# A change to a kernel

A Trainium2 kernel in raw Bass. Each change is traced through the code before it is run; then its result is given, and at the end why.

## The inputs

From the reference program:

~~~python
kernel_name = 'mk_decoder_preln_d1_seqx_r2_27ced6'
~~~

The reference program's inputs, by name, type and shape:

~~~text
x: float32 [4, 1024, 1024]
ctx_1024: float32 [4, 1024, 512]
L0_attn_Wq: float32 [1024, 1024]
L0_attn_Wk: float32 [1024, 1024]
L0_attn_Wv: float32 [1024, 1024]
L0_attn_Wo: float32 [1024, 1024]
L0_xattn_Wq: float32 [128, 512]
L0_xattn_bq: float32 [128]
L0_xattn_Wk: float32 [128, 512]
L0_xattn_bk: float32 [128]
L0_ffn_gate_weight: float32 [64, 1024]
L0_ffn_gate_up_proj: float32 [64, 768, 1024]
L0_ffn_down_proj: float32 [64, 1024, 384]
L0_ffn_similarity: float32 [64, 64]
~~~

## The kernel

This version passes the check below. Parts that the changes do not touch are left out, as marked.

~~~python
from contextlib import ExitStack
import numpy as np
import concourse.bass as bass
from concourse import mybir
F32 = mybir.dt.float32
F32R = mybir.dt.float32r
BF16 = mybir.dt.bfloat16
I32 = mybir.dt.int32
U32 = mybir.dt.uint32
ALU = mybir.AluOpType
ACT = mybir.ActivationFunctionType
AX = mybir.AxisListType
P = 128
B, S, H = 4, 1024, 1024
NH, HD = 16, 64
HB = H // P
TB = S // P
NP = NH // 2
C, D = 512, 128
CB = C // P
E, TOPK, SELK, F = 64, 8, 4, 384
FB = F // P
BANK = 512
GQ = BANK // P
EPS = 1e-5
MASKED = -1e30
class Memory:
    def __init__(self, nc, scope):
        self.nc, self.scope = nc, scope
    def sb(self, name, shape, dt=F32):
        return self.scope.enter_context(self.nc.sbuf_tensor(name, shape, dt))
    def ps(self, name, shape, dt=F32):
        return self.scope.enter_context(self.nc.psum_tensor(name, shape, dt))
    def sem(self, name):
        return self.scope.enter_context(self.nc.semaphore(name))
def raw(ap):
    return ap.bitcast(F32)
def stand_alone(eng, passed):
    eng.sem_inc(passed, 1)
def constants(nc, m):
    ident = m.sb("ident", [P, P])
    ident16 = m.sb("ident16", [P, P], BF16)
    mask16 = m.sb("mask16", [P, P], BF16)
    half = m.sb("minus_half", [P, TB])
    made = m.sem("const_made")
    passed = m.sem("passed")
    with nc.Block() as block:
        @block.gpsimd
        def _(pool):
            pool.memset(ident[:, :], 0.0).then_inc(made, 1)
            pool.memset(ident16[:, :], 0.0).then_inc(made, 1)
            pool.memset(mask16[:, :], 0.0).then_inc(made, 1)
            pool.memset(half[:, :], -0.5).then_inc(made, 1)
            pool.wait_ge(made, 4)
            for t in (ident, ident16):
                pool.affine_select(out=t[:, :], in_=t[:, :], compare_op=ALU.not_equal, fill=1.0,
                                   base=0, pattern=[[-1, P]], channel_multiplier=1).then_inc(made, 1)
            pool.affine_select(out=mask16[:, :], in_=mask16[:, :], compare_op=ALU.is_ge, fill=MASKED,
                               base=0, pattern=[[-1, P]], channel_multiplier=1).then_inc(made, 1)
            pool.wait_ge(made, 7)
    return ident, ident16, mask16, half, passed
def self_attention(nc, const, x, wqkv, cos, sin, attn_out):
    ident, ident16, mask16, half, passed = const
    W = 3 * P
    UNITS = [(h, g) for h in range(2) for g in range(S // BANK)]
    NU = len(UNITS)
    KB = [GQ * (g + 1) for _, g in UNITS]
    STEPS = [(u, kb) for u in range(NU) for kb in range(KB[u])]
    NS = len(STEPS)
# ... lines 70 to 84 stand in the diff
            order.append(("probs", s))
            if s % PER == 1 and (s < PER or not last):
                order.append(("qk", s // PER))
        return {key: i for i, key in enumerate(order)}
    with ExitStack() as scope:
        m = Memory(nc, scope)
        stats = m.sb("ln1_stats", [P, TB, 2, 6])
        mean_var = m.sb("ln1_mean_var", [P, TB, 2])
        rstd = m.sb("ln1_rstd", [P, TB])
        xt_hi = m.sb("xt_hi", [P, HB, S], F32R)
        xt_lo = m.sb("xt_lo", [P, HB, S], F32R)
        w_raw = m.sb("w_raw", [P, SLOTS, W])
        w_hi = m.sb("w_hi", [P, HB, W], F32R)
        w_lo = m.sb("w_lo", [P, HB, W], F32R)
        cos_sb = m.sb("cos_sb", [P, TB, 2, HD // 2])
        sin_sb = m.sb("sin_sb", [P, TB, 2, HD])
        r_cos = m.sb("r_cos", [P, 4, HD])
        r_sin = m.sb("r_sin", [P, 4, HD])
        rotated = m.sb("rotated", [P, 4, 2, HD])
        qk_hi = [m.sb(f"qk_hi{i}", [P, 4, S], F32R) for i in range(2)]
        q_lo = [m.sb(f"q_lo{i}", [P, 2, S], F32R) for i in range(2)]
        v = [m.sb(f"v{i}", [P, TB, 2, 2, HD], F32R) for i in range(2)]
        neg_max = m.sb("neg_max", [P, NQ])
        row_sum = m.sb("row_sum", [P, NQ])
        inv_sum = m.sb("inv_sum", [P, NQ])
        probs = [m.sb(f"probs{g}", [P, GQ, BANK * (g + 1)]) for g in range(S // BANK)]
        x_tile = probs[1][:, 0:2, :]
        pt_hi = m.sb("pt_hi", [P, 2, BANK], F32R)
        pt_lo = m.sb("pt_lo", [P, 2, BANK], F32R)
        out_t = m.sb("out_t", [P, 2, BANK])
        ps_s = m.ps("ps_s", [P, 2, 2 * BANK])
        ps_t = m.ps("ps_t", [P, 2, BANK])
        ps_o = m.ps("ps_o", [P, BANK])
        ps_qkv = m.ps("ps_qkv", [P, BANK])
        x_in = [m.sem(f"x_in{i}") for i in range(2)]
        w_in = [m.sem(f"w_in{i}") for i in range(SLOTS)]
        tab_in = m.sem("tab_in")
        ln_step, ln_eps, ln_rstd = m.sem("ln_step"), m.sem("ln_eps"), m.sem("ln_rstd")
        xn_ok, xt_ok, xt_hi_ok, xt_lo_ok = (m.sem(n) for n in ("xn_ok", "xt_ok", "xt_hi_ok", "xt_lo_ok"))
        w_hi_ok, w_lo_ok, w_early = m.sem("w_hi_ok"), m.sem("w_lo_ok"), m.sem("w_early")
        qkv_ok, qkv_read = m.sem("qkv_ok"), m.sem("qkv_read")
        v_hi_ok, rot_step, rot_ok = m.sem("v_hi_ok"), m.sem("rot_step"), m.sem("rot_ok")
        tile_ok, tile_hi_ok, tile_lo_ok = m.sem("tile_ok"), m.sem("tile_hi_ok"), m.sem("tile_lo_ok")
        s_ok, max_ok, exp_ok = m.sem("s_ok"), m.sem("max_ok"), m.sem("exp_ok")
        inv_ok, norm_ok, pv_ok = m.sem("inv_ok"), m.sem("norm_ok"), m.sem("pv_ok")
        o_half, o_ok, o_out = m.sem("o_half"), m.sem("o_ok"), [m.sem(f"o_out{i}") for i in range(2)]
        def first_tile(j):
            return j * NT + TB - 1
        def for_pairs(eng, ln, prologue, attention, drain):
            with eng.Fori(0, B) as b:
                ln(b)
                j = b * NP
                prologue(b, j)
                attention(j, 0, True, False)
                with eng.Fori(0, (NP - 2) // 2) as two:
                    attention(j + two * 2 + 1, 1, False, False)
                    attention(j + two * 2 + 2, 0, False, False)
                attention(j + (NP - 1), 1, False, True)
                drain(j + (NP - 1))
        block = scope.enter_context(nc.Block())
        @block.sync
        def _(sp):
            def load_w(pair, k):
                sp.dma_start(w_raw[:, k % SLOTS, :], wqkv[pair, k * P:(k + 1) * P, :]).then_inc(w_in[k % SLOTS], 16)
            def rest_and_next(j, pair, next_pair):
                for k in range(SLOTS, HB):
                    sp.wait_ge(w_lo_ok, j * HB + k - SLOTS + 1)
                    load_w(pair, k)
                for k in range(SLOTS):
                    sp.wait_ge(w_lo_ok, j * HB + k + SLOTS + 1)
                    load_w(next_pair, k)
            sp.dma_start(cos_sb[:, :, :, :], cos.rearrange("(t p) a d -> p t a d", p=P)).then_inc(tab_in, 16)
            sp.dma_start(sin_sb[:, :, :, :], sin.rearrange("(t p) a d -> p t a d", p=P)).then_inc(tab_in, 16)
            for k in range(SLOTS):
                load_w(0, k)
            with sp.Fori(0, B) as b:
                for t in range(TB):
                    if t < 2:
                        sp.wait_ge(tile_ok, b * NP * NT)
                    else:
                        sp.wait_ge(xt_ok, b * TB + t - 1)
                    sp.dma_start(x_tile[:, t % 2, :], x[b, t * P:(t + 1) * P, :]).then_inc(x_in[t % 2], 16)
                with sp.Fori(0, NP - 1) as pair:
                    rest_and_next(b * NP + pair, pair, pair + 1)
                rest_and_next(b * NP + (NP - 1), NP - 1, 0)
            for k in range(SLOTS):
                sp.wait_ge(w_in[k], 16 * (2 * B * NP + 1))
        @block.gpsimd
        def _(pool):
            def rest_of_w(j, k):
# ... lines 175 to 182 stand in the diff
                    pool.tensor_scalar(rstd[:, t:t + 1], mean_var[:, t, 1:2], EPS, 1.0, ALU.add, ALU.mult).then_inc(ln_eps, 1)
                    pool.wait_ge(ln_eps, b * TB + t + 1)
                    pool.tensor_tensor(rstd[:, t:t + 1], rstd[:, t:t + 1], half[:, 0:1], ALU.pow).then_inc(ln_rstd, 1)
# ... lines 186 to 216 stand in the diff
                    store(b, NP - 1, u)
            for i in range(2):
                pool.wait_ge(o_out[i], 16 * B * NP * NU // 2)
        @block.tensor
        def _(pe):
            def ln(b):
                pe.wait_ge(exp_ok, b * NP * NQ)
                for t in range(TB):
                    pe.wait_ge(xn_ok, b * TB + t + 1)
                    if t >= 2:
                        pe.wait_ge(xt_lo_ok, b * TB + t - 1)
                    for k in range(HB):
                        mm = pe.transpose(ps_s[:, t % 2, k * P:(k + 1) * P], x_tile[:, t % 2, k * P:(k + 1) * P], ident[:, :])
                    mm.then_inc(xt_ok, 1)
            def qkv(j, t, part, out):
                for n in part:
                    k, term = divmod(n, 3)
                    if t == 0 and term == 0:
                        pe.wait_ge(w_lo_ok, j * HB + k + 1)
# ... lines 236 to 242 stand in the diff
            def turn_qk(j, t, start, at):
                pe.wait_ge(rot_ok, j * TB + t + 1)
                pe.wait_ge(tile_lo_ok, start + (at - 1 if at >= 2 else 0))
                for r in range(4):
                    mm = pe.transpose(ps_t[:, at % 2, r * P:(r + 1) * P], rotated[:, r, :, :].rearrange("p a d -> p (a d)"), ident[:, :])
                mm.then_inc(tile_ok, 1)
            def scores(j, slot, u, i):
                h, g = UNITS[u]
                n = GQ * u + i
                qb = GQ * g + i
                keys = P * (qb + 1)
                for c in range(0, keys, BANK):
                    w = max(min(BANK, keys - c), 2 * P)
                    out = ps_s[:, n % 2, c:c + w]
                    pe.matmul(out, qk_hi[slot][:, h, qb * P:(qb + 1) * P], qk_hi[slot][:, 2 + h, c:c + w],
                              start=True, stop=False, skip_group_check=True)
                    pe.matmul(out, q_lo[slot][:, h, qb * P:(qb + 1) * P], qk_hi[slot][:, 2 + h, c:c + w],
                              start=False, stop=True, skip_group_check=True)
                mm = pe.matmul(ps_s[:, n % 2, qb * P:(qb + 1) * P], ident16[:, :], mask16[:, :],
                               start=False, stop=True, skip_group_check=True)
                mm.then_inc(s_ok, 1)
            def prologue(b, j):
                pe.wait_ge(xt_lo_ok, b * TB + TB)
                stand_alone(pe, passed)
                pe.wait_ge(qkv_read, j * TB)
                for t in range(TB):
                    if t >= 2:
                        pe.wait_ge(qkv_read, j * TB + t - 1)
# ... lines 271 to 282 stand in the diff
                pe.wait_ge(tile_lo_ok, tile)
                if kb == 0:
                    pe.wait_ge(o_ok, j * NU + u)
                off = P * max(0, kb - GQ * g)
                both = v[slot][:, kb, h, :, :].rearrange("p a d -> p (a d)")
                pe.matmul(ps_o[:, off:], both, pt_hi[:, s % 2, off:], start=(kb == 0), stop=False, skip_group_check=True)
                pe.matmul(ps_o[:, off:], both, pt_lo[:, s % 2, off:], start=False, stop=True,
                          skip_group_check=True).then_inc(pv_ok, 1)
            def attention(j, slot, first, last):
                tiles = tile_order(last)
                for s, (u, kb) in enumerate(STEPS):
                    h, g = UNITS[u]
                    group, place = divmod(s, PER)
                    if kb == 0:
                        pe.wait_ge(norm_ok, j * NQ + GQ * (u + 1))
                    at = tiles["probs", s]
                    pe.wait_ge(tile_lo_ok, first_tile(j) + (at - 1))
# ... lines 300 to 317 stand in the diff
                        weigh_values(j - 1, 1 - slot, NS - 1, first_tile(j))
                    if not last:
                        if place == 0:
                            pe.wait_ge(qkv_read, j * TB + TB + group)
                        qkv(j + 1, group, PARTS[place], ps_qkv[:, 0:W])
                    if place == 1 and group == 0:
                        turn_qk(j, TB - 1, j * NT, TB - 1 + tiles["qk", 0])
                    elif place == 1 and not last:
                        turn_qk(j + 1, group - 1, j * NT, TB - 1 + tiles["qk", group])
            def drain(j):
                weigh_values(j, 1, NS - 1, (j + 1) * NT)
            for_pairs(pe, ln, prologue, attention, drain)
        @block.scalar
        def _(act):
            def split_w(j, k):
                act.wait_ge(w_in[k % SLOTS], 16 * (j * 2 + k // SLOTS + 1))
# ... lines 334 to 341 stand in the diff
                                   ps_s[:, t % 2, :].rearrange("p (k c) -> p k c", c=P), ACT.Copy).then_inc(xt_hi_ok, 1)
            def split_v(j, slot, t, bank):
                act.wait_ge(qkv_ok, j * TB + t + 1)
                act.activation(v[slot][:, t, :, 0, :], bank[:, 2 * P:W].rearrange("p (h d) -> p h d", d=HD), ACT.Copy).then_inc(v_hi_ok, 1)
            def split_qk(slot, t, start, at):
                act.wait_ge(tile_ok, start + (at + 1))
                act.activation(qk_hi[slot][:, :, t * P:(t + 1) * P],
                               ps_t[:, at % 2, :].rearrange("p (r c) -> p r c", c=P), ACT.Copy).then_inc(tile_hi_ok, 1)
            def exps(j, u, i):
                h, g = UNITS[u]
                n = GQ * u + i
                act.wait_ge(max_ok, j * NQ + n + 1)
                keys = P * (GQ * g + i + 1)
                act.activation(probs[g][:, i, 0:keys], ps_s[:, n % 2, 0:keys], ACT.Exp,
                               bias=neg_max[:, n:n + 1], accum_out=row_sum[:, n:n + 1]).then_inc(exp_ok, 1)
            def normalise(j, u, i):
                h, g = UNITS[u]
                n = GQ * u + i
                keys = P * (GQ * g + i + 1)
                act.wait_ge(inv_ok, j * NQ + n + 1)
                act.activation(probs[g][:, i, 0:keys], probs[g][:, i, 0:keys], ACT.Copy, scale=inv_sum[:, n:n + 1]).then_inc(norm_ok, 1)
            def lo_summand(j, u):
                h, g = UNITS[u]
                act.wait_ge(pv_ok, j * NS + steps_from(u + 1))
                act.wait_ge(o_out[u % 2], (j * 2 + u // 2) * 16)
# ... lines 367 to 373 stand in the diff
                    split_w(j, k)
                act.wait_ge(s_ok, j * NQ)
                act.wait_ge(pv_ok, j * NS)
                for t in range(TB):
                    split_v(j, 0, t, ps_qkv if t % 2 else ps_s[:, 0, :])
# ... lines 379 to 399 stand in the diff
                        act.wait_ge(pv_ok, j * NS + s - 1)
                    elif not first:
                        act.wait_ge(pv_ok, j * NS - 1)
                    off = P * max(0, kb - GQ * g)
                    act.activation(pt_hi[:, s % 2, off:], ps_t[:, (TB - 1 + at) % 2, off:], ACT.Copy).then_inc(tile_hi_ok, 1)
# ... lines 405 to 440 stand in the diff
        def _(dve):
            dve.wait_ge(tab_in, 32)
            def ln(b):
                def moments(t):
                    dve.wait_ge(x_in[t % 2], (b * (TB // 2) + t // 2) * 16 + 16)
                    for c in range(2):
                        dve.bn_stats(stats[:, t, c, :], x_tile[:, t % 2, c * BANK:(c + 1) * BANK]).then_inc(ln_step, 1)
                    dve.wait_ge(ln_step, (b * TB + t) * 3 + 2)
                    stand_alone(dve, passed)
                    dve.bn_aggr(mean_var[:, t, :], stats[:, t, :, :].rearrange("p a s -> p (a s)")).then_inc(ln_step, 1)
                def normalise(t):
                    dve.wait_ge(ln_rstd, b * TB + t + 1)
                    dve.tensor_scalar(x_tile[:, t % 2, :], x_tile[:, t % 2, :], mean_var[:, t, 0:1], rstd[:, t:t + 1],
                                      ALU.subtract, ALU.mult).then_inc(xn_ok, 1)
                def rest_of_x(t):
                    dve.wait_ge(xt_hi_ok, b * TB + t + 1)
                    dve.tensor_tensor(xt_lo[:, :, t * P:(t + 1) * P],
                                      ps_s[:, t % 2, :].rearrange("p (k c) -> p k c", c=P),
                                      raw(xt_hi[:, :, t * P:(t + 1) * P]), ALU.subtract).then_inc(xt_lo_ok, 1)
                moments(0)
                for t in range(TB):
                    normalise(t)
                    if t >= 1:
                        rest_of_x(t - 1)
                    if t + 1 < TB:
                        moments(t + 1)
                rest_of_x(TB - 1)
            def rotate(j, slot, t, bank, turned):
                n = j * TB + t
                dve.wait_ge(v_hi_ok, n + 1)
                half_d = HD // 2
                qk = bank[:, 0:2 * P].rearrange("p (a h d) -> p a h d", a=2, d=HD)
                s = r_sin[:, :, :].rearrange("p (a h) d -> p a h d", a=2)
                sb_ = sin_sb[:, t, :, :].unsqueeze(2).broadcast_to([P, 2, 2, HD])
                dve.wait_ge(rot_ok, n)
                dve.tensor_tensor(r_cos[:, :, :].rearrange("p (a h) (c d) -> p a (h c) d", a=2, c=2),
                                  bank[:, 0:2 * P].rearrange("p (a h d) -> p a h d", a=2, d=half_d),
                                  cos_sb[:, t, :, :].unsqueeze(2).broadcast_to([P, 2, 4, half_d]), ALU.mult).then_inc(rot_step, 1)
                dve.tensor_tensor(s[:, :, :, 0:half_d], qk[:, :, :, half_d:], sb_[:, :, :, 0:half_d], ALU.mult).then_inc(rot_step, 1)
                dve.tensor_tensor(s[:, :, :, half_d:], qk[:, :, :, 0:half_d], sb_[:, :, :, half_d:], ALU.mult).then_inc(rot_step, 1)
                dve.tensor_tensor(v[slot][:, t, :, 1, :], bank[:, 2 * P:W].rearrange("p (h d) -> p h d", d=HD),
                                  raw(v[slot][:, t, :, 0, :]), ALU.subtract).then_inc(qkv_read, 1)
                dve.wait_ge(rot_step, n * 3 + 3)
                dve.wait_ge(tile_ok, turned)
                dve.tensor_tensor(rotated[:, :, :, :],
                                  r_cos[:, :, :].unsqueeze(2).broadcast_to([P, 4, 2, HD]),
                                  r_sin[:, :, :].unsqueeze(2).broadcast_to([P, 4, 2, HD]), ALU.add).then_inc(rot_ok, 1)
            def rest_of_qk(slot, t, start, at):
                dve.wait_ge(tile_hi_ok, start + (at + 1))
                a = slice(t * P, (t + 1) * P)
                both = ps_t[:, at % 2, :].rearrange("p (r c) -> p r c", c=P)
                dve.tensor_tensor(q_lo[slot][:, :, a], both[:, 0:2, :], raw(qk_hi[slot][:, 0:2, a]), ALU.subtract)
                dve.tensor_tensor(qk_hi[slot][HD:P, 2:4, a], both[HD:P, 2:4, :], raw(qk_hi[slot][HD:P, 2:4, a]),
                                  ALU.subtract).then_inc(tile_lo_ok, 1)
            def maxima(j, u, i):
                h, g = UNITS[u]
                n = GQ * u + i
                dve.wait_ge(s_ok, j * NQ + n + 1)
                keys = P * (GQ * g + i + 1)
                dve.tensor_reduce(neg_max[:, n:n + 1], ps_s[:, n % 2, 0:keys], AX.X, ALU.max, negate=True).then_inc(max_ok, 1)
            def invert(j, u, i):
                n = GQ * u + i
                dve.wait_ge(exp_ok, j * NQ + n + 1)
                stand_alone(dve, passed)
                dve.reciprocal(inv_sum[:, n:n + 1], row_sum[:, n:n + 1]).then_inc(inv_ok, 1)
            def add_parts(j, u):
                h, g = UNITS[u]
                dve.wait_ge(o_half, j * NU + u + 1)
                dve.tensor_tensor(out_t[h * HD:(h + 1) * HD, u % 2, :], ps_o[0:HD, :],
                                  out_t[(1 - h) * HD:(2 - h) * HD, u % 2, :], ALU.add).then_inc(o_ok, 1)
            def prologue(b, j):
                for t in range(TB):
# ... lines 513 to 523 stand in the diff
                for s, (u, kb) in enumerate(STEPS):
                    h, g = UNITS[u]
                    group, place = divmod(s, PER)
                    for args in fresh:
                        invert(*args)
                    fresh = []
                    at = tiles["probs", s]
                    dve.wait_ge(tile_hi_ok, first_tile(j) + (at + 1))
# ... lines 532 to 556 stand in the diff
def mix_features(nc, const, logits, x, attn_out, wo, ctx_t, xw, xbias, gate, rows, out):
    ident, ident16, mask16, half, passed = const
    HALVES = H // BANK
    with ExitStack() as scope:
        m = Memory(nc, scope)
        wo_hi = m.sb("wo_hi", [P, HB, H], F32R)
        wo_lo = m.sb("wo_lo", [P, HB, H], F32R)
        xw_hi = m.sb("xw_hi", [P, CB, 2 * D], F32R)
        xw_lo = m.sb("xw_lo", [P, CB, 2 * D], F32R)
        bias = m.sb("xattn_bias", [P, 2])
        gate_sb = m.sb("gate_sb", [P, HB, E])
        at_hi = m.sb("at_hi", [P, TB, S], F32R)
        at_lo = m.sb("at_lo", [P, TB, S], F32R)
        split = m.sb("split", [P, 4, H], F32R)
        qk = m.sb("xattn_qk", [P, 4, S], F32R)
        stage = m.sb("stage", [P, 2, H])
        work = m.sb("work", [P, 2, H])
        res = m.sb("residual", [P, 2, H])
        x3_t = m.sb("x3_t", [P, HB, P])
        small = m.sb("mix_small", [P, 8, 4])
        stats = m.sb("mix_stats", [P, 2, 2, 6])
        mean_var = m.sb("mix_mean_var", [P, 2, 2])
        rstd = m.sb("mix_rstd", [P, 2])
        ps_a = m.ps("ps_a", [P, H])
        ps_b = m.ps("ps_b", [P, H])
        ps_t2 = m.ps("ps_t2", [P, H])
        ps_r = m.ps("ps_r", [P, 2, BANK])
        ps_e = [ps_a, ps_b]
        zero_ok, zero_out = m.sem("zero_ok"), m.sem("zero_out")
        w_in = [m.sem(f"mix_w_in{i}") for i in range(2)]
        small_in = m.sem("mix_small_in")
        w_hi_ok, w_lo_ok = m.sem("mix_w_hi"), m.sem("mix_w_lo")
        ctx_in, ctx_hi, ctx_lo = m.sem("ctx_in"), m.sem("ctx_hi"), m.sem("ctx_lo")
        proj_ok, proj_hi, proj_lo = m.sem("proj_ok"), m.sem("proj_hi"), m.sem("proj_lo")
        e_ok, emax_ok, eexp_ok, einv_ok, enorm_ok = (m.sem(n) for n in ("e_ok", "emax_ok", "eexp_ok", "einv_ok", "enorm_ok"))
        et_ok, et_hi, et_lo = m.sem("et_ok"), m.sem("et_hi"), m.sem("et_lo")
        ot_in, res_in = [m.sem(f"ot_in{i}") for i in range(2)], [m.sem(f"res_in{i}") for i in range(2)]
        ot_hi, ot_lo = m.sem("ot_hi"), m.sem("ot_lo")
        wo_ok, x1_ok = m.sem("wo_ok"), m.sem("x1_ok")
        ln_step, ln_eps, ln_rstd, ln_ok = (m.sem(n) for n in ("mix_ln_step", "mix_ln_eps", "mix_ln_rstd", "mix_ln_ok"))
        t2_ok, t2_hi, t2_lo = m.sem("t2_ok"), m.sem("t2_hi"), m.sem("t2_lo")
        xm_ok, x2_ok, x2_out, x3_out = m.sem("xm_ok"), m.sem("x2_ok"), m.sem("x2_out"), m.sem("x3_out")
        t3_ok, t3_read, r_ok, r_read = m.sem("t3_ok"), m.sem("t3_read"), m.sem("r_ok"), m.sem("r_read")
        order = [(2, 0)]
        for i in range(TB):
            order += [(2, i + 1)] * (i + 1 < TB) + [(3, i)]
        LN = {what: n for n, what in enumerate(order)}
        block = scope.enter_context(nc.Block())
        @block.sync
        def _(sp):
            sp.wait_ge(zero_ok, 1)
            sp.dma_start(rows[0:P, 0:H], res[:, 0, :]).then_inc(zero_out, 16)
# ... lines 609 to 670 left out
        def _(pe):
            def split_product(out, a_hi, a_lo, w_hi, w_lo, first, last):
                pe.matmul(out, a_hi, w_hi, start=first, stop=False)
                pe.matmul(out, a_hi, w_lo, start=False, stop=False)
                return pe.matmul(out, a_lo, w_hi, start=False, stop=last)
            pe.wait_ge(w_lo_ok, HB + 1)
            pe.wait_ge(small_in, 32)
            with pe.Fori(0, B) as b:
# ... lines 679 to 689 left out
                def energies(i):
# ... lines 691 to 693 left out
                    for c in range(HALVES):
                        n = slice(c * BANK, (c + 1) * BANK)
                        mm = split_product(ps_e[i % 2][:, n], qk[:, 0, a], qk[:, 1, a], qk[:, 2, n], qk[:, 3, n], True, True)
# ... lines 697 to 769 left out
        def _(act):
# ... lines 771 to 775 left out
            with act.Fori(0, B) as b:
                for n in range(2):
# ... lines 778 to 785 left out
                    for w in range(2):
                        act.wait_ge(proj_ok, (b * 2 + n) * 2 + w + 1)
                        act.activation(qk[:, 2 * w, n * BANK:(n + 1) * BANK], ps_r[:, w, :], ACT.Identity,
                                       bias=bias[:, w:w + 1]).then_inc(proj_hi, 1)
                def exps(i):
                    act.wait_ge(emax_ok, b * TB + i + 1)
                    if i >= 2:
                        act.wait_ge(et_ok, b * TB + i - 1)
                    else:
                        act.wait_ge(t3_ok, b * TB)
                        act.wait_ge(x3_out, b * TB * 16)
                    act.activation(work[:, i % 2, :], ps_e[i % 2][:, :], ACT.Exp, bias=small[:, i, 0:1],
                                   accum_out=small[:, i, 1:2]).then_inc(eexp_ok, 1)
# ... lines 799 to 802 left out
                exps(0)
                for i in range(TB):
                    if i + 1 < TB:
                        exps(i + 1)
# ... lines 807 to 840 left out
        def _(dve):
# ... lines 842 to 846 left out
            with dve.Fori(0, B) as b:
                for n in range(2):
# ... lines 849 to 854 left out
                    for w in range(2):
                        dve.wait_ge(proj_hi, (b * 2 + n) * 2 + w + 1)
                        a = slice(n * BANK, (n + 1) * BANK)
                        dve.scalar_tensor_tensor(out=qk[:, 2 * w + 1, a], in0=ps_r[:, w, :], scalar=bias[:, w:w + 1],
                                                 in1=raw(qk[:, 2 * w, a]), op0=ALU.add, op1=ALU.subtract).then_inc(proj_lo, 1)
                def maxima(i):
                    dve.wait_ge(e_ok, b * TB + i + 1)
                    dve.tensor_reduce(small[:, i, 0:1], ps_e[i % 2][:, :], AX.X, ALU.max, negate=True).then_inc(emax_ok, 1)
# ... lines 863 to 872 left out
                maxima(0)
                for i in range(TB):
                    if i + 1 < TB:
                        maxima(i + 1)
# ... lines 877 to 923 left out
def route(nc, const, logits, lo16, hi16, starts, similarity, rows):
    ident, passed = const[0], const[-1]
    N = B * TB
    G = BANK // P
    R = BANK // E
    with ExitStack() as scope:
# ... lines 930 to 935 left out
        first = m.sb("first", [P, N, E])
# ... lines 937 to 957 left out
        blocks = m.sb("blocks", [P, E])
# ... lines 959 to 966 left out
        z_ok, exp_ok, picked_ok, votes_ok = (m.sem(n) for n in ("z_ok", "p_exp_ok", "picked_ok", "votes_ok"))
# ... lines 968 to 995 left out
        def _(act):
            act.wait_ge(z_ok, 1)
            act.activation(prob[:, :, :], prob[:, :, :], ACT.Exp).then_inc(exp_ok, 1)
# ... lines 999 to 1038 left out
        def _(dve):
# ... lines 1040 to 1056 left out
            dve.wait_ge(exp_ok, 1)
# ... lines 1058 to 1067 left out
            after(dve.tensor_tensor(first[:, :, :], experts, each(top_f[:, :, 0], E), ALU.is_equal))
            for k in range(1, SELK):
                after(dve.tensor_tensor(hit[:, :, :], experts, each(top_f[:, :, k], E), ALU.is_equal))
                after(dve.tensor_tensor(first[:, :, :], first[:, :, :], hit[:, :, :], ALU.add))
            after(dve.tensor_tensor(hit[:, :, :], rest[:, :, :], first[:, :, :], ALU.subtract))
            with nc.allow_low_precision(reason="counts up to 32 are exact in bfloat16"):
                dve.tensor_reduce(picked[:, 0, :], first[:, :, :].rearrange("p n e -> p e n"), AX.X, ALU.add)
# ... lines 1075 to 1116 left out
            after(dve.tensor_scalar(blocks[:, :], count[:, :], 1.0, None, ALU.max))
            after(dve.tensor_tensor_scan(ends[:, :], zeros[:, :], blocks[:, :], 0.0, ALU.add, ALU.add))
# ... lines 1119 to 1121 left out
def experts(nc, const, lo16, hi16, starts, w_gu, w_down, rows, out):
    ident, passed = const[0], const[-1]
    N = B * TB
# ... lines 1125 to 1128 left out
    with ExitStack() as scope:
# ... lines 1130 to 1197 left out
        def _(pool):
# ... lines 1199 to 1212 left out
            def body(e, g, first):
# ... lines 1214 to 1229 left out
        def _(pe):
            def split_product(out, a_hi, a_lo, w_hi, w_lo, first, last):
                pe.matmul(out, a_hi, w_hi, start=first, stop=False)
                pe.matmul(out, a_hi, w_lo, start=False, stop=False)
                return pe.matmul(out, a_lo, w_hi, start=False, stop=last)
# ... lines 1235 to 1254 left out
            def body(e, g, first):
                def first_layer(f):
# ... lines 1257 to 1262 left out
                    for k in range(HB):
                        if first and k % 2 == 0:
# ... lines 1265 to 1273 left out
                def second_layer(f):
# ... lines 1275 to 1277 left out
                    for c in range(H // BANK):
                        if first:
# ... lines 1280 to 1286 left out
                if first:
# ... lines 1288 to 1298 left out
        def _(act):
# ... lines 1300 to 1311 left out
            def body(e, g, first):
# ... lines 1313 to 1333 left out
                if first:
                    split("gu", 0)
                finish(g)
                if first:
                    split("gu", 1)
                silu_of(0)
                if first:
# ... lines 1341 to 1343 left out
                if first:
# ... lines 1345 to 1347 left out
                if first:
                    split("dn", 1)
                split_h(2)
                if first:
# ... lines 1352 to 1356 left out
        def _(dve):
# ... lines 1358 to 1402 left out
            def body(e, g, first):
# ... lines 1404 to 1418 left out
                if first:
                    rest_of("gu", 0)
                if first:
                    rest_of("gu", 1)
                multiply(0)
                if first:
# ... lines 1425 to 1427 left out
                if first:
# ... lines 1429 to 1431 left out
                if first:
                    rest_of("dn", 1)
                rest_of_h(2)
                if first:
# ... lines 1436 to 1446 left out
                if first:
# ... lines 1448 to 1459 left out
def host_layout(i):
    i = {n: np.asarray(a) for n, a in i.items()}
    qkv = np.stack([i[f"L0_attn_W{n}"].T.reshape(H, NP, P) for n in "qkv"], 2)
    cos, sin = rope_tables()
    tidy = np.ascontiguousarray
    return {
        "x": i["x"],
        "wqkv": tidy(qkv.transpose(1, 0, 2, 3).reshape(NP, H, 3 * P)),
# ... lines 1468 to 1477 left out
def build(nc, x, wqkv, cos, sin, wo, ctx_t, xw, xbias, gate, similarity, w_gu, w_down, out):
    attn_out = nc.dram_tensor("attn_out", (B, NP, P, S), F32, kind="Internal").ap()
# ... lines 1480 to 1491 left out
def kernel(**inputs):
# ... lines 1493 to 1496 left out
    args = {n: nc.dram_tensor(n, a.shape, mybir.dt.from_np(a.dtype), kind="ExternalInput").ap() for n, a in arrays.items()}
    out = nc.dram_tensor("out", (P + B * S, H), F32, kind="ExternalOutput").ap()
    build(nc, **args, out=out)
    r = run_bass_kernel_spmd(nc, [arrays], core_ids=[0])
    return r.results[0]["out"][P:].reshape(B, S, H)
~~~

## The check

Each version is built for the chip and then run in the instruction-level simulator with its race detector on. The run must end, and the outputs must be finite and agree with the reference within bounds. A version can fail by a data race, a semaphore race, a deadlock, NaN or inf, wrong values, a read of memory that it has not written, or a refusal by the build. The simulator fills memory that was never written with NaN and refuses most reads of bytes that still belong to an earlier tile.

## Change 1, to the kernel above

~~~diff
--- before.py
+++ after.py
@@ -70,15 +70,18 @@
     PER = NS // TB
     NQ = GQ * NU
     PARTS = [range(i * 3 * HB // PER, (i + 1) * 3 * HB // PER) for i in range(PER)]
-    EARLY = 3
-    W_OF_STEP = [range(EARLY, 6), range(6, HB)]
     SLOTS = 4
+    W_OF_STEP = {NS - 2: (2, (0, 1)), NS - 1: (2, (2, 3)), 0: (1, (4, 5)), 1: (1, (6, 7))}
     NT = NS + TB
     def steps_from(u):
         return sum(KB[:u])
-    def next_queries(s):
+    def next_queries(s, last):
         u, kb = STEPS[s]
-        return {0: [0], 1: [1, 2], 2: [3]}.get(kb, []) if KB[u] == GQ else ([kb // 2] if kb % 2 == 0 else [])
+        if KB[u] == GQ:
+            then = [(u + 1, kb + 1)] if kb + 1 < GQ else []
+        else:
+            then = [(u + 1, kb // 2)] if kb % 2 == 0 else [(u + 2, 0)] if kb == KB[u] - 1 else []
+        return [(unit // NU, unit % NU, i) for unit, i in then if unit < NU or not last]
     def tile_order(last):
         order = []
         for s in range(NS):
@@ -175,8 +178,6 @@
                 pool.wait_ge(w_hi_ok, j * HB + k + 1)
                 pool.tensor_tensor(w_lo[:, k, :], w_raw[:, k % SLOTS, :], raw(w_hi[:, k, :]), ALU.subtract).then_inc(w_lo_ok, 1)
             def ln(b):
-                for k in range(EARLY, SLOTS):
-                    rest_of_w(b * NP, k)
                 for t in range(TB):
                     pool.wait_ge(ln_step, (b * TB + t) * 3 + 3)
                     stand_alone(pool, passed)
@@ -186,31 +187,31 @@
             def prologue(b, j):
                 for k in range(SLOTS, HB):
                     rest_of_w(j, k)
-                for k in range(EARLY):
+                for k in range(SLOTS):
                     rest_of_w(j + 1, k)
             def store(b, pair, u):
                 h, g = UNITS[u]
                 pool.wait_ge(o_ok, (b * NP + pair) * NU + u + 1)
                 pool.dma_start(attn_out[b, pair, h * HD:(h + 1) * HD, g * BANK:(g + 1) * BANK],
                                out_t[h * HD:(h + 1) * HD, u % 2, :]).then_inc(o_out[u % 2], 16)
-            for k in range(EARLY):
+            for k in range(SLOTS):
                 rest_of_w(0, k)
             with pool.Fori(0, B) as b:
                 ln(b)
                 prologue(b, b * NP)
-                for k in range(EARLY, HB):
+                for k in range(SLOTS, HB):
                     rest_of_w(b * NP + 1, k)
                 for u in range(NU - 1):
                     store(b, 0, u)
-                for k in range(EARLY):
+                for k in range(SLOTS):
                     rest_of_w(b * NP + 2, k)
                 with pool.Fori(1, NP - 1) as pair:
-                    for k in range(EARLY, HB):
+                    for k in range(SLOTS, HB):
                         rest_of_w(b * NP + pair + 1, k)
                     store(b, pair - 1, NU - 1)
                     for u in range(NU - 1):
                         store(b, pair, u)
-                    for k in range(EARLY):
+                    for k in range(SLOTS):
                         rest_of_w(b * NP + pair + 2, k)
                 store(b, NP - 2, NU - 1)
                 for u in range(NU):
@@ -236,7 +237,7 @@
                     a = slice(t * P, (t + 1) * P)
                     xs, ws = ((xt_hi, w_hi), (xt_hi, w_lo), (xt_lo, w_hi))[term]
                     mm = pe.matmul(out, xs[:, k, a], ws[:, k, :], start=(n == 0), stop=(n == 3 * HB - 1))
-                    if t == TB - 1 and n == 3 * EARLY - 1:
+                    if t == TB - 1 and n == 3 * SLOTS - 1:
                         mm.then_inc(w_early, 1)
                 if part[-1] == 3 * HB - 1:
                     mm.then_inc(qkv_ok, 1)
@@ -271,12 +272,12 @@
                     qkv(j, t, range(3 * HB), ps_qkv[:, 0:W] if t % 2 else ps_s[:, 0, 0:W])
                     if t >= 1:
                         turn_qk(j, t - 1, j * NT, t - 1)
-                pe.wait_ge(tile_lo_ok, j * NT + GQ)
+                pe.wait_ge(tile_lo_ok, j * NT + GQ + 1)
                 pe.wait_ge(qkv_read, j * TB + TB - 1)
-                for i in range(GQ):
-                    if i >= 2:
-                        pe.wait_ge(exp_ok, j * NQ + i - 1)
-                    scores(j, 0, 0, i)
+                for n in range(GQ + 1):
+                    if n >= 2:
+                        pe.wait_ge(exp_ok, j * NQ + n - 1)
+                    scores(j, 0, n // GQ, n % GQ)
             def weigh_values(j, slot, s, tile):
                 u, kb = STEPS[s]
                 h, g = UNITS[u]
@@ -300,18 +301,15 @@
                     for i in range(max(0, kb - GQ * g), GQ):
                         mm = pe.transpose(ps_t[:, (TB - 1 + at) % 2, i * P:(i + 1) * P], probs[g][:, i, kb * P:(kb + 1) * P], ident[:, :])
                     mm.then_inc(tile_ok, 1)
-                    if u + 1 < NU:
-                        for i in next_queries(s):
-                            if u == 0:
-                                pe.wait_ge(tile_lo_ok, first_tile(j) + (tiles["qk", 0] + 1 if i == GQ - 1 else 0))
-                            pe.wait_ge(exp_ok, j * NQ + GQ * (u + 1) + i - 1)
-                            scores(j, slot, u + 1, i)
-                    elif not last:
-                        for i in next_queries(s):
-                            if i == 0:
-                                pe.wait_ge(tile_lo_ok, first_tile(j) + tiles["qk", GQ] + 1)
-                            pe.wait_ge(exp_ok, j * NQ + NQ + i - 1)
-                            scores(j + 1, 1 - slot, 0, i)
+                    for ahead, unit, i in next_queries(s, last):
+                        if unit == 1 and not ahead:
+                            pe.wait_ge(tile_lo_ok, first_tile(j) + (tiles["qk", 0] + 1 if i == GQ - 1 else 0))
+                        elif unit == 1:
+                            pe.wait_ge(tile_lo_ok, first_tile(j) + tiles["qk", GQ + 1] + 1)
+                        elif unit == 0 and i == 0:
+                            pe.wait_ge(tile_lo_ok, first_tile(j) + tiles["qk", GQ] + 1)
+                        pe.wait_ge(exp_ok, (j + ahead) * NQ + GQ * unit + i - 1)
+                        scores(j + ahead, (slot + ahead) % 2, unit, i)
                     if s > 0:
                         weigh_values(j, slot, s - 1, first_tile(j) + tiles["probs", s - 1] + 1)
                     elif not first:
@@ -334,8 +332,6 @@
                 act.activation(w_hi[:, k, :], w_raw[:, k % SLOTS, :], ACT.Copy).then_inc(w_hi_ok, 1)
             def ln(b):
                 act.wait_ge(qkv_ok, b * NP * TB)
-                for k in range(EARLY, SLOTS):
-                    split_w(b * NP, k)
                 for t in range(TB):
                     act.wait_ge(xt_ok, b * TB + t + 1)
                     act.activation(xt_hi[:, :, t * P:(t + 1) * P],
@@ -367,7 +363,7 @@
                 act.activation(out_t[(1 - h) * HD:(2 - h) * HD, u % 2, :], ps_o[HD:P, :], ACT.Copy).then_inc(o_half, 1)
             def early_weights(j):
                 act.wait_ge(w_early, j)
-                for k in range(EARLY):
+                for k in range(SLOTS):
                     split_w(j, k)
             def prologue(b, j):
                 for k in range(SLOTS, HB):
@@ -379,21 +375,16 @@
                     if t >= 1:
                         split_qk(0, t - 1, j * NT, t - 1)
                 early_weights(j + 1)
-                for i in range(GQ):
-                    exps(j, 0, i)
-                for i in range(GQ):
-                    normalise(j, 0, i)
+                for n in range(GQ + 1):
+                    exps(j, n // GQ, n % GQ)
+                for n in range(GQ + 1):
+                    normalise(j, n // GQ, n % GQ)
             def attention(j, slot, first, last):
                 tiles = tile_order(last)
                 fresh = []
                 for s, (u, kb) in enumerate(STEPS):
                     h, g = UNITS[u]
                     group, place = divmod(s, PER)
-                    if s < len(W_OF_STEP) and not last:
-                        if s == 0:
-                            act.wait_ge(qkv_ok, j * TB + TB)
-                        for k in W_OF_STEP[s]:
-                            split_w(j + 1, k)
                     at = tiles["probs", s]
                     act.wait_ge(tile_ok, first_tile(j) + (at + 1))
                     if s > 0:
@@ -405,36 +396,34 @@
                     for args in fresh:
                         normalise(*args)
                     fresh = []
+                    if kb == 0 and u > 0:
+                        lo_summand(j, u - 1)
+                    elif s == 0 and not first:
+                        lo_summand(j - 1, NU - 1)
                     if place == PER - 1 and not last:
                         if group == 0:
                             act.wait_ge(pv_ok, j * NS)
                         split_v(j + 1, 1 - slot, group, ps_qkv)
-                        if group == TB - 1:
-                            early_weights(j + 2)
-                    for i in next_queries(s):
-                        if u + 1 == NU and last:
-                            continue
-                        if i == 0:
-                            act.wait_ge(tile_ok, first_tile(j) + (tiles["probs", steps_from(u) - 1] + 1 if u > 0 else 0))
-                        if u + 1 < NU:
-                            args = (j, u + 1, i)
-                        else:
-                            args = (j + 1, 0, i)
-                        exps(*args)
-                        fresh.append(args)
+                    for ahead, unit, i in next_queries(s, last):
+                        exps(j + ahead, unit, i)
+                        fresh.append((j + ahead, unit, i))
                     if place == 1 and group == 0:
                         split_qk(slot, TB - 1, j * NT, TB - 1 + tiles["qk", 0])
                     elif place == 1 and not last:
                         if group == 1:
                             act.wait_ge(s_ok, j * NQ)
                         split_qk(1 - slot, group - 1, j * NT, TB - 1 + tiles["qk", group])
-                    if kb == 0 and u > 0:
-                        lo_summand(j, u - 1)
-                    elif s == 0 and not first:
-                        lo_summand(j - 1, NU - 1)
+                    if s in W_OF_STEP and not last:
+                        ahead, blocks = W_OF_STEP[s]
+                        if ahead == 2:
+                            act.wait_ge(w_early, j + 2)
+                        else:
+                            act.wait_ge(qkv_ok, j * TB + TB)
+                        for k in blocks:
+                            split_w(j + ahead, k)
             def drain(j):
                 lo_summand(j, NU - 1)
-            for k in range(EARLY):
+            for k in range(SLOTS):
                 split_w(0, k)
             for_pairs(act, ln, prologue, attention, drain)
         @block.vector
@@ -513,11 +502,11 @@
                     rotate(j, 0, t, ps_qkv if t % 2 else ps_s[:, 0, :], j * NT + t)
                     if t >= 1:
                         rest_of_qk(0, t - 1, j * NT, t - 1)
-                for i in range(GQ):
-                    maxima(j, 0, i)
-                    if i >= 1:
-                        invert(j, 0, i - 1)
-                invert(j, 0, GQ - 1)
+                for n in range(GQ + 1):
+                    maxima(j, n // GQ, n % GQ)
+                    if n >= 1:
+                        invert(j, 0, n - 1)
+                invert(j, 1, 0)
             def attention(j, slot, first, last):
                 tiles = tile_order(last)
                 fresh = []
@@ -532,25 +521,19 @@
                     off = P * max(0, kb - GQ * g)
                     dve.tensor_tensor(pt_lo[:, s % 2, off:], ps_t[:, (TB - 1 + at) % 2, off:], raw(pt_hi[:, s % 2, off:]),
                                       ALU.subtract).then_inc(tile_lo_ok, 1)
-                    for i in next_queries(s):
-                        if u + 1 == NU and last:
-                            continue
-                        if u + 1 < NU:
-                            args = (j, u + 1, i)
-                        else:
-                            args = (j + 1, 0, i)
-                        maxima(*args)
-                        fresh.append(args)
+                    for ahead, unit, i in next_queries(s, last):
+                        maxima(j + ahead, unit, i)
+                        fresh.append((j + ahead, unit, i))
+                    if kb == 0 and u > 0:
+                        add_parts(j, u - 1)
+                    elif s == 0 and not first:
+                        add_parts(j - 1, NU - 1)
                     if place == PER - 1 and not last:
                         rotate(j + 1, 1 - slot, group, ps_qkv, first_tile(j) + tiles["qk", group] + 1)
                     if place == 1 and group == 0:
                         rest_of_qk(slot, TB - 1, j * NT, TB - 1 + tiles["qk", 0])
                     elif place == 1 and not last:
                         rest_of_qk(1 - slot, group - 1, j * NT, TB - 1 + tiles["qk", group])
-                    if kb == 0 and u > 0:
-                        add_parts(j, u - 1)
-                    elif s == 0 and not first:
-                        add_parts(j - 1, NU - 1)
             def drain(j):
                 add_parts(j, NU - 1)
             for_pairs(dve, ln, prologue, attention, drain)
~~~

### Trace

1. Hunks in order.
 - Constants: `EARLY = 3` goes and `SLOTS = 4` takes its place. `W_OF_STEP` is now keyed by step. `next_queries(s, last)` returns (ahead, unit, query).
 - Pool: `ln` loses its weight loop; prologue and main loops use SLOTS. Touches `w_lo`, `w_raw`, `w_lo_ok`.
 - PE `qkv`: `w_early` fires at n == 11.
 - PE prologue: five queries, `tile_lo_ok` wait at `j * NT + GQ + 1`. Touches `ps_s`, `qk_hi`, `q_lo`.
 - PE attention: new score schedule and waits.
 - ACT: `ln` loses its weight loop, early weights use SLOTS, the prologue handles five queries, and in attention the exps, `lo_summand` and weight splits move. Touches `probs`, `row_sum`, `out_t`, `w_hi`.
 - DVE: the prologue handles five queries; attention issues `maxima` by the new list, and `add_parts` moves earlier.

2. Constants. KB = [4, 8, 4, 8], NS = 24, PER = 3, NQ = 16, NT = 32. Units begin at steps 0, 4, 12 and 16. Query n = 4·unit + i.
 - s=0, 1, 2 give n=5, 6, 7; s=3 gives none.
 - s=4, 6, 8, 10 give n=8..11; s=11 gives unit 3, n=12.
 - s=12, 13, 14 give n=13, 14, 15.
 - s=16, 18, 20, 22 give the next pair's n=0..3; s=23 gives unit 5, that is (1, 1, 0), the next pair's n=4.
 With `last`, the units from 4 up are filtered. Together with the prologue's n=0..4, every query is scored exactly once and in order.

3. Weights. Can w_hi[0..3] be overwritten while still being read? n == 11 is k=3, term 2, the last use of k<4, and it lies in PARTS[1] = 8..15. For t=7 that part is issued at s=22. ACT's s=22 entry does `act.wait_ge(w_early, j + 2)`: qkv of pairs 0..j+1 gives j+2 increments. PE reaches it without anything later from ACT: its s=22 scores need exps from s=20 and `weigh_values` needs tile 21. Blocks 4..7 wait `qkv_ok` at `j * TB + TB`, reached before s=0. PE at s=1 needs k up to 5, split at the end of ACT s=0; at s=2 it needs k up to 7, split at the end of s=1. Pool's sequence 0..3, 4..7, 0..3 matches ACT's order, and its stores in between need only earlier units. This closes.

4. Early exps into `probs[1]`. Does n=12 at s=11 overwrite data still to be transposed? Step 11 has kb=7, so `range(max(0, kb - GQ * g), GQ)` is row 3 alone. Row 0 was last read at kb=4, s=8, and ACT has already waited `tile_ok` for s=11. The same holds at s=23 for row 0. In the prologue, n=4 lands on the bytes of `x_tile`; ACT's `act.wait_ge(xt_ok, b * TB + t + 1)` for t=7 precedes it. Closed by those two waits.

5. `ps_s` reuse. `pe.wait_ge(exp_ok, (j + ahead) * NQ + GQ * unit + i - 1)` means queries up to n-2 are exponentiated, which frees half n % 2. For s=23 of pair 0 it is 16+4+0-1 = 19, so next-pair n=0..2 are done; n=2 ran at s=20. Closes.

6. Key tiles for n=4. keys = 640, and `w = max(min(BANK, keys - c), 2 * P)` makes the second chunk 256 columns, so key tile 5 is read although the new prologue wait covers only tiles 0..4. Is tile 5 unordered? Before n=4, PE waits for three exps. exp 0 on ACT comes after `split_qk` of tile 6, and it waits `max_ok`, raised by a DVE reduce placed after `rest_of_qk` of tile 6. The Trainium skill's TensorE page gives ACT and DVE as strict FIFO queues, and its VectorE page says a following op normally starts only once the pipeline has drained, though it warns that this drain is not a data-visibility fence. Here semaphores also carry the chain, so at most a weak doubt remains. In steady state, at s=23 `pe.wait_ge(tile_lo_ok, first_tile(j) + (at - 1))` has at = 31, which covers the "qk" 6 entry (tile 5). That one closes firmly.

7. Moved output work. ACT `lo_summand` and DVE `add_parts` now stand earlier in the step. At s=4, ACT waits `pv_ok` for 4 steps; PE issues that PV in step 4 after n=8, which needs only exps up to n=6. At s=0 of a later pair, PE's n=5 needs exps up to n=3, done at s=22. DVE `add_parts` follows `o_half`, which ACT raises before its `split_v`. No cycle here.

8. The `fresh` lists. DVE runs `for args in fresh: invert(*args)` at the start of the next step, and ACT runs `normalise(*args)` in the next step. Both lists begin with `fresh = []` inside `attention`, once per call. Is every entry consumed?
 - n=7 at s=2 is consumed at s=3; n=11 at s=10 is consumed at s=11; n=12 at s=11 is consumed at s=12; n=15 at s=14 is consumed at s=15. The next pair's n=3, at s=22, is consumed at s=23.
 - The next pair's n=4 is appended at s=23, after that step's loop over `fresh`. The for loop then ends; the next printed line on both engines is `def drain`. The following `attention` call starts with an empty list.
 So `invert(j + 1, 1, 0)` and `normalise(j + 1, 1, 0)` are never emitted. The former schedule's last entry was at s=22, so nothing was lost there.

9. Consequence by counts, batch 0.
 - Pair 0: the prologue does inverts n=0..4, five in all. Attention adds n=5..15, reaching 16, and next-pair n=0..3, reaching 20. `inv_ok` = 20, `norm_ok` = 20 and `exp_ok` = 21 (n=4 was exponentiated).
 - Pair 1, s=0: norm_ok ≥ 16+4 = 20 passes. n=5 is scored and exponentiated: `exp_ok` = 22.
 - Pair 1, s=1: DVE inverts n=5, raising `inv_ok` to 21. ACT writes pt_hi, then normalises n=5 with `act.wait_ge(inv_ok, j * NQ + n + 1)` = 22, and stops.
 - DVE goes on: pt_lo, maxima n=6, the qk tail if its ACT half existed. The qk tail at s=1 (place 1, group 0) needs `split_qk`, which ACT issues after the normalise, so DVE stops there on `tile_hi_ok`. Even beyond it, the invert of n=6 would need `exp_ok` = 23, and that exp also stands behind ACT's blocked wait.
 - No other line increments `inv_ok`, and the only invert that could bring 22 is on DVE, behind the blocked wait. ACT and DVE wait on each other; PE, Pool and SP follow.

10. Could anything fail earlier? Pair 0 of batch 0 runs through with balanced counts: n=4 is inverted by the explicit `invert(j, 1, 0)` and normalised by the ACT loop over GQ + 1. The only earlier doubt is the padded read of tile 5 in step 6, which the exp/max chain orders.

11. Forecast. The dropped entry at s=23 is certain on every schedule: `inv_ok` is one short from pair 1 onward and ACT's normalise of n=5 can never start. A hang is expected in the second pair. The unnormalised row 0 of the next unit 1 would give wrong values, but is not reached. A race on key tile 5 is only a remote alternative.

Verdict before the run: it deadlocks (chance of passing: 3 in 100).

### Result

The version deadlocked.

~~~text
DeadlockException: Deadlock detected!
simulate(): machine quiescent with 9 timeline(s) still parked — deadlock:
  Core 0: DVE waits for ACT, ACT waits for DVE.
  The program has branches, so an instruction said to be still to come may never run.
  Core 0: DVE is stuck at I-5787 (TensorTensor, kernel.py:481): tile_hi_ok (Sem125) is 41 and must be >= 42. ACT I-3453 (Activation, kernel.py:344) adds 1 on each pass of its loop, and ACT is stuck in that loop at I-3983; 127 more instructions would add to it.
  Core 0: ACT is stuck at I-3983 (Activation, kernel.py:358): inv_ok (Sem130) is 21 and must be >= 22. DVE I-5336 (Reciprocal, kernel.py:494) adds 1 on each pass of its loop, and DVE is stuck in that loop at I-5787; 60 more instructions would add to it.
  Core 0: PL is stuck at I-501 (TensorTensor, kernel.py:179): w_hi_ok (Sem116) is 22 and must be >= 23. ACT I-3427 (Activation, kernel.py:332) adds 1 on each pass of its loop, and ACT is stuck in that loop at I-3983; 31 more instructions would add to it.
  Core 0: SP is stuck at I-11287 (FusedRegOps, just before kernel.py:151): w_lo_ok (Sem117) is 22 and must be >= 23. PL I-388 (TensorTensor, kernel.py:179) adds 1 on each pass of its loop, and PL is stuck in that loop at I-501; 23 more instructions would add to it.
  Core 0: PE
~~~

## Trying a fix

Steps 8 and 9 found this: `inv_ok` at 21 against 22 is ACT's `normalise` of n=5, and `tile_hi_ok` at 41 against 42 is DVE's `rest_of_qk` behind it. The list must cross the pair boundary on both engines; seeding it there keeps the one-step delay.

~~~diff
--- before.py
+++ after.py
@@ -382,5 +382,5 @@
             def attention(j, slot, first, last):
                 tiles = tile_order(last)
-                fresh = []
+                fresh = [] if first else [(j, 1, 0)]
                 for s, (u, kb) in enumerate(STEPS):
                     h, g = UNITS[u]
@@ -510,5 +510,5 @@
             def attention(j, slot, first, last):
                 tiles = tile_order(last)
-                fresh = []
+                fresh = [] if first else [(j, 1, 0)]
                 for s, (u, kb) in enumerate(STEPS):
                     h, g = UNITS[u]
~~~

Each later pair now inverts and normalises n=4 in step 0, so both semaphores rise by 16 per pair. The exp it needs stands in ACT's previous step 23, and DVE's invert needs nothing later from ACT, so no cycle forms. The prologue still serves the first pair, so nothing is doubled. The remaining risk is a fault hidden behind the hang, in the moved weight splits or the padded key read of tile 5. Chance of passing: 88 in 100.

The patched version passed the check.

The run confirms that carrying n=4 across the pair boundary on both engines removes the hang, and it showed no second fault; the patched version was not run on a chip. It cures the fault and gives up nothing of the change. Both seeds went in together, so the run does not show what either does alone. The forecast's two remaining risks, the weight splits and the read of key tile 5, did not show.

## Why change 1 failed

The rule comes from the code: every query needs one reciprocal and one normalise, and each `wait_ge` on `inv_ok` counts its own query and all the queries before it. Before the change the last entry was queued at s=22 and used at s=23, so an empty list at the next call lost nothing.

A chip would hang too (not run): ACT and DVE queues are strict FIFO by the Trainium skill, and nothing else raises these semaphores.

The trace in hindsight. Steps 8 and 9 decided it, and the message bears them out, the stop at the qk tail included.

Step 3 is false in "its s=22 scores need exps from s=20". Query 3 waits for `exp_ok` at (j + 1)·16 + 2, so only the next pair's queries 0 and 1 are needed, the latter exponentiated at s=18. Its conclusion stands.

The doubt in step 6 about key tile 5 in the prologue concerns lines the repair leaves alone. The patched version has the same read, and the checker raised no race there; that settles nothing about the chip.

To carry over. When a software pipeline gains an item queued in the last step of a call, check that the list carrying it survives into the next call on every engine that consumes it, and count the semaphore across that boundary.
